# A change to a kernel

A Trainium2 kernel in raw Bass. Each change is traced through the code before it is run; then its result is given, and at the end why.

## The inputs

The reference program's inputs, by name, type and shape:

~~~text
x: float32 [12500, 128]
src: int32 [412500]
dst: int32 [412500]
edge_attr_64: float32 [412500, 64]
L0_gnn_W_in: float32 [128, 128]
L0_gnn_b_in: float32 [128]
L0_gnn_W_out: float32 [128, 128]
L0_gnn_b_out: float32 [128]
L0_gnn_w_ih: float32 [384, 256]
L0_gnn_w_hh: float32 [384, 128]
L0_gnn_b_ih: float32 [384]
L0_gnn_b_hh: float32 [384]
L1_gnn_W1: float32 [320, 128]
L1_gnn_b1: float32 [128]
L1_gnn_W2: float32 [128, 128]
L1_gnn_b2: float32 [128]
L1_gnn_Wa: float32 [64, 1]
L1_gnn_ba: float32 [1]
~~~

## The kernel

This version passes the check below. Parts that the changes do not touch are left out, as marked.

~~~python
import concourse.bass as bass
from concourse import mybir
import numpy as np
F32 = mybir.dt.float32
I32 = mybir.dt.int32
BF16 = mybir.dt.bfloat16
ALU = mybir.AluOpType
ACT = mybir.ActivationFunctionType
AXX = mybir.AxisListType.X
P = 128
N, D, E, BOND = 12500, 128, 412500, 64
NB = -(-N // P)
NPAD = NB * P
LAST = N - (NB - 1) * P
HU, HV = 13, 8
BK = HU * HV
# ... lines 17 to 20 left out
HALF = RING // 2
QUAD = 4
# ... lines 23 to 25 left out
SG = 27
SCOLS = P * SG
assert SCOLS >= SLOTS + RING
HS = SLOTS // 2
SIDE = HS * P
# ... lines 31 to 39 left out
QPS = 5
QSTEPS = HS // HALF
# ... lines 42 to 47 left out
MIX = 16
assert MIX >= HALF + QPS and (QSTEPS + 1) * MIX <= S_COLS
HC, CG = 110, 5
# ... lines 51 to 55 left out
HEAD = 2
# ... lines 57 to 73 left out
TRIO = 3
assert SG % TRIO == 0 and TRIO * P <= 512
GRPS = 4
DEEP = GRPS * HALF
LOOK = 2 * GRPS
# ... lines 79 to 81 left out
class Chain:
    def __init__(self, engine, sem):
        self.engine, self.sem, self.base, self.turn, self.per, self.n = engine, sem, 0, 0, 0, 0
    def loop(self, turn, per):
        self.turn, self.per, self.n = turn, per, 0
    def end(self, turns):
        assert self.n == self.per, (self.n, self.per)
        self.base += turns * self.per
        self.turn, self.per, self.n = 0, 0, 0
# ... lines 91 to 98 left out
    def wait(self, mark=None):
# ... lines 100 to 107 left out
class Core:
    def __init__(self, nc, ins, out):
# ... lines 110 to 118 left out
        self.before = sb("before", [P, P], BF16)
        self.after = sb("after", [P, P], BF16)
        self.ident_b = sb("ident_b", [P, P], BF16)
        self.ones = sb("ones", [P, P], BF16)
        self.ones_f = sb("ones_f", [P, P])
# ... lines 124 to 141 left out
        self.sum_out = self.p3_flat[:, 0:(NB + 1) * (D + 1)].rearrange("p (b d) -> p b d", d=D + 1)
        self.spare = self.p3_flat[:, (NB + 1) * (D + 1):(NB + 1) * XW]
        self.bank = [nc.alloc_psum_tensor(f"bank{n}", [P, 512], F32) for n in range(8)]
# ... lines 145 to 149 left out
        self.edges = [dram("edges_a", [SIDE_ROWS + P, REC]), dram("edges_b", [SIDE_ROWS + P, REC])]
# ... lines 151 to 169 left out
    def sem(self, name):
        self.stage_sems.append(self.nc.alloc_semaphore(name))
        return self.stage_sems[-1]
# ... lines 173 to 180 left out
def load_constants_and_count(c):
# ... lines 182 to 191 left out
    after = scratch[:, 7000:7000 + TT // 2].bitcast(BF16)
# ... lines 193 to 207 left out
    with nc.Block() as block:
# ... lines 209 to 250 left out
        def _(pool):
            pool.memset(raw[:, 1, TT:TT + 1], (1 << 30)).then_inc(s_fill, 1)
            pool.memset(c.ones[:, :], 1.0).then_inc(s_z, 1)
            pool.memset(c.ones_f[:, :], 1.0).then_inc(s_z, 1)
            pool.memset(c.part(spare + REC + D, 8), 0.0).then_inc(s_z, 1)
            pool.memset(c.zeros_b[:, :], 0.0).then_inc(s_z, 1)
            pool.memset(c.acc[:, :, :], 0.0).then_inc(c.s_acc0, 1)
            pool.wait_ge(c.s_acc0, 1)
# ... lines 259 to 299 left out
        def _(pe):
# ... lines 301 to 304 left out
            with pe.Fori(0, HSTEPS // 2) as i:
                for n in range(2):
                    pe.wait_ge(s_dig, 4 * i + 2 * n + 2)
                    for t in range(0, HC, CG):
                        last = nc.tensor.matmul(cross, us[n][:, t:t + CG, :].rearrange("p t d -> p (t d)"),
# ... lines 310 to 315 left out
            for t in range(CG):
                last = nc.tensor.matmul(counts, c.ident[0:CG * HU, t * HU:(t + 1) * HU],
# ... lines 318 to 321 left out
def make_slot_tables(c, jobs, label, scratch):
# ... lines 323 to 331 left out
    with nc.Block() as block:
        @block.sync
        def _(sp):
            for k, (row, slotno, tables, col, limit, shift_by) in enumerate(jobs):
                sg = slotno.shape[1]
                if k:
                    sp.wait_ge(s_made, 4 * k)
                sp.dma_start(cnt, c.cnt_dram[row:row + 1, :].to_broadcast([P, BK])).then_inc(s_in, 16)
                sp.wait_ge(s_made, 4 * k + 4)
                sp.dma_start(c.run_dram[row:row + 1, :], rest[0:1, :]).then_inc(s_out, 16)
                made = (part(576, sg).bitcast(I32), part(640, sg).bitcast(I32), part(512, sg).bitcast(BF16)[:, 0:sg])
                for table, values in zip(tables, made):
                    sp.dma_start(table[:, col:col + P * sg].rearrange("o (p s) -> (o p) s", p=P),
                                 values).then_inc(s_out, 16)
            sp.wait_ge(s_out, 64 * len(jobs))
        @block.vector
        def _(dve):
            step = Chain(dve, s_step)
            step.link(nc.vector.memset(zero, 0.0))
            for k, (row, slotno, tables, col, limit, shift_by) in enumerate(jobs):
# ... lines 352 to 354 left out
                starts, blocks = part(576, sg).bitcast(I32), part(640, sg).bitcast(I32)
# ... lines 356 to 378 left out
S_STARTS, S_BLOCKS, D_STARTS, D_BLOCKS = 0, 32, 64, 96
# ... lines 380 to 400 left out
        def _(sp):
            sp.dma_start(run, c.run_dram[0:1, 0:NB].to_broadcast([TP, NB])).then_inc(s_run, 16)
            sp.wait_ge(s_run, 16)
# ... lines 404 to 427 left out
        def _(pe):
            unsorted = nc.tensor.value_load(c.flag[0:1, 0:1], min_val=0, max_val=E)
            with pe.If(unsorted > 0):
                with pe.Fori(0, TU) as i:
                    for k in range(PT):
                        pe.wait_ge(s_h, i * PT + k + 1)
                        pe.wait_ge(s_pos, i * PT + k)
                        nc.tensor.matmul(ranks, c.before[0:TP, 0:TP], hot, start=True, stop=True)
                        nc.tensor.matmul(totals, c.ones[0:TP, 0:TP], hot, start=True, stop=True).then_inc(s_rank, 1)
# ... lines 437 to 458 left out
def slot_values(c, engine, row, first, n, most=None):
    if most is None:
        most = {S_STARTS: SIDE, D_STARTS: E}.get(row, NB)
    return c.nc.values_load_multi_w_load_instructions(
        c.tab[row:row + 1, bass.ds(first, n)], engines=(engine,), min_val=0, max_val=most,
        skip_runtime_bounds_check_because="make_slot_tables clamps them")[1]
def list_ids_by_slot(c):
# ... lines 466 to 469 left out
    STEPS, W = SG // TRIO, TRIO * P
    area = lambda first, words: c.p3_flat[:, first:first + words]
    starts = area(0, SG).bitcast(I32)
    blocks = area(64, SCOLS // 2).bitcast(BF16)
# ... lines 474 to 490 left out
    with nc.Block() as block:
# ... lines 492 to 508 left out
        def _(pool):
            pool.wait_ge(s_tab, 48)
            for t in range(STEPS):
                if t >= 2:
                    pool.wait_ge(s_cast, t - 1)
                for j in range(TRIO):
                    pool.indirect_dma_start(
                        out=raw[t % 2][:, j * 2 * P:(j + 1) * 2 * P], out_offset=None, in_=runs,
                        in_offset=bass.IndirectOffsetOnAxis(ap=starts[:, t * TRIO + j:t * TRIO + j + 1], axis=0),
                    ).then_inc(s_raw[t % 2], 16)
# ... lines 519 to 558 left out
        def _(pe):
            for t in range(STEPS):
                pe.wait_ge(s_cast, t + 1)
                if t >= 2:
                    pe.wait_ge(s_made, 2 * (t - 1))
                for j in range(TRIO):
                    for k in range(2):
                        last = nc.tensor.transpose(turned[k][t % 2][:, j * P:(j + 1) * P], ids[t % 2][:, j, k, :], c.ident)
                last.then_inc(s_turned, 1)
        @block.scalar
        def _(act):
            for t in range(STEPS):
                act.wait_ge(s_turned, t + 1)
                if t >= 2:
                    act.wait_ge(s_out[t % 2], 16 * (t // 2))
                nc.scalar.copy(lists[t % 2][:, :, DST, :], grouped(turned[1][t % 2])).then_inc(s_dst, 1)
def sum_in_first(c):
    nc = c.nc
    s_tab, s_ready, s_zero, s_go = c.sem("p_tables"), c.sem("p_iota"), c.sem("p_zeroed"), c.sem("p_go")
    s_ids, s_g = c.sems("p_ids_in", LOOK), c.sems("p_gathered", DEEP)
# ... lines 579 to 583 left out
    W = D + 1
    IN_BANKS = ((0, 3), (3, 6), (6, HALF))
    NI, ADDED_0 = len(IN_BANKS), 2 * HALF
    TURNS_P = B_GROUP // LOOK
    gath = c.part(0, DEEP * W).rearrange("p (k r) -> p k r", k=DEEP)
# ... lines 589 to 607 left out
    with nc.Block() as block:
        @block.sync
        def _(sp):
            def load_ids(u, g):
                sp.dma_start(ids[g][:, GATHER:BUCKET + 1, :].rearrange("p f k -> p (f k)"),
                             c.slots_d[:, bass.ds(u, 1), GATHER * HALF:(BUCKET + 1) * HALF]
                             .rearrange("p o w -> p (o w)")).then_inc(s_ids[g], 16)
                sp.dma_start(ids[g][:, BUCKET + 1, :],
                             c.slots_d[:, bass.ds(u + B_GROUP, 1), BUCKET * HALF:(BUCKET + 1) * HALF]
                             .rearrange("p o w -> p (o w)")).then_inc(s_ids[g], 16)
# ... lines 618 to 637 left out
        def _(dve):
            nc.vector.tensor_copy(c.iota_p, c.iota).then_inc(s_ready, 1)
            nc.vector.memset(gath[:, :, D:W], 1.0).then_inc(s_zero, 1)
            nc.vector.memset(c.p3_x[:, NB - 1:NB + 1, :], 0.0).then_inc(s_zero, 1)
            nc.vector.memset(none, 0.0).then_inc(s_zero, 1)
            dve.wait_ge(s_zero, 3)
            dve.wait_ge(s_ready, 1)
            def mark(i, g, ahead=0):
                u = i * LOOK + (LOOK * ahead + g)
                dve.wait_ge(s_ids[g], 32 * i + (32 * ahead + 32))
# ... lines 648 to 655 left out
            def turn(i):
                for g in range(LOOK):
                    u = i * LOOK + g
                    mark(i, (g + 1) % LOOK, ahead=(g + 1) // LOOK)
                    blocks = slot_values(c, mybir.EngineType.DVE, D_BLOCKS, u * HALF, HALF)
                    for r, (a, b) in enumerate(IN_BANKS):
                        dve.wait_ge(s_agg, u * NI + (GRPS * NI + r + 1))
                        for k in range(a, b):
                            to = c.acc[:, bass.ds(blocks[k], 1), :].rearrange("p o d -> p (o d)")
                            dve.wait_ge(s_acc, u * HALF + (k + ADDED_0))
                            nc.vector.tensor_tensor(to, sums[g % 2][r][:, (k - a) * W:(k - a + 1) * W], to,
                                                    ALU.add).then_inc(s_acc, 1)
                    nc.vector.tensor_copy(kept[:, :, bass.ds(u * HALF, HALF)], counted[g % 2]).then_inc(s_kept, 1)
# ... lines 669 to 692 left out
        def _(act):
            act.wait_ge(s_zero, 3)
            act.dma_start(c.p3_x[:, 0:NB - 1, :], c.ins["x"][0:(NB - 1) * P, :].rearrange("(b p) d -> p b d", p=P)).then_inc(s_x, 16)
            act.dma_start(c.p3_x[0:LAST, NB - 1, :], c.ins["x"][(NB - 1) * P:N, :]).then_inc(s_x, 16)
            act.dma_start(c.x_pad[0:N, :], c.ins["x"]).then_inc(c.s_xpad, 16)
            aside = nc.scalar.value_load(c.flag[0:1, 1:2], min_val=0, max_val=E + P)
            for k in range(COPIES):
                rows_k = E // COPIES
                into = c.bond_d[bass.ds(aside + k * rows_k, rows_k), :]
                act.dma_start(into.rearrange("(s a r) b -> a s (r b)", s=STRIPES, r=PACKET),
                              c.ins["bond"][k * rows_k:(k + 1) * rows_k, :].rearrange(
                                  "(s a r) b -> a s (r b)", s=STRIPES, r=PACKET)).then_inc(c.s_copy[k], 16)
            act.wait_ge(s_x, 32)
            act.wait_ge(c.s_xpad, 16)
        @block.gpsimd
        def _(pool):
            pool.wait_ge(s_zero, 3)
            with pool.Fori(0, TURNS_P) as i:
                for g in range(LOOK):
                    u = i * LOOK + g
                    pool.wait_ge(s_ids[g], 32 * i + 32)
                    pool.wait_ge(s_agg, u * NI + NI)
                    pool.sem_inc(s_go, 1)
                    for k in range(HALF):
                        at = g % GRPS * HALF + k
                        pool.indirect_dma_start(
                            out=gath[:, at, 0:D], out_offset=None, in_=c.ins["x"],
                            in_offset=bass.IndirectOffsetOnAxis(ap=ids[g][:, GATHER, k:k + 1].bitcast(I32), axis=0),
                        ).then_inc(s_g[at], 16)
        @block.tensor
        def _(pe):
            pe.sem_inc(s_kept, 2)
            pe.sem_inc(s_agg, GRPS * NI)
            pe.sem_inc(s_acc, ADDED_0)
            pe.wait_ge(s_zero, 3)
# ... lines 728 to 734 left out
            with pe.Fori(0, TURNS_P) as i:
                for g in range(LOOK):
                    u = i * LOOK + g
                    pe.wait_ge(s_hot, u + 1)
                    for r, (a, b) in enumerate(IN_BANKS):
# ... lines 740 to 742 left out
                        for k in range(a, b):
                            at = g % GRPS * HALF + k
                            pe.wait_ge(s_g[at], 32 * i + 16 * (g // GRPS + 1))
                            last = nc.tensor.matmul(sums[g % 2][r][:, (k - a) * W:(k - a + 1) * W], hot[g % 2][:, k, :],
                                                    gath[:, at, :], start=True, stop=True)
                        last.then_inc(s_agg, 1)
# ... lines 749 to 752 left out
            for j in range(-(-TILES // SAME)):
# ... lines 754 to 756 left out
                for t in range(a, b):
                    last = nc.tensor.transpose(c.bank[j % 2][:, (t - a) * BK:(t - a + 1) * BK], tiles[:, t * P:(t + 1) * P],
                                               c.ident[0:BK, 0:BK])
                last.then_inc(s_turned, 1)
def sort_records(c):
# ... lines 762 to 808 left out
    with nc.Block() as block:
        @block.sync
        def _(sp):
            mixed = c.tab[S_BLOCKS:S_BLOCKS + 1, 0:(QSTEPS + 1) * MIX].rearrange("o (u m) -> o u m", m=MIX)
            def load_ids(t, n):
                sp.dma_start(ids[n].rearrange("p g f k -> p g (f k)"),
                             c.slots_d[:, bass.ds(t * GRPS, GRPS), BUCKET * HALF:PLANES * HALF]).then_inc(s_ids[n], 16)
            def load_rows(u, n):
                sp.dma_start(row_w[n][:, :, 0:ROW],
                             c.slot_rows_d[0:1, bass.ds(u * (HALF * ROW) + AHEAD_R * ROW, HALF * ROW)]
                             .rearrange("o (k w) -> o k w", w=ROW).to_broadcast([P, HALF, ROW])).then_inc(s_row[n], 16)
            def load_bonds(u, q):
                starts = slot_values(c, mybir.EngineType.SP, D_STARTS, u * HALF, QUAD)
                for k, start in zip(range(QUAD * q, QUAD * (q + 1)), starts):
                    sp.dma_start(rec[:, k, HEAD:IDS], c.bond_d[bass.ds(start, P), :]).then_inc(s_bond[q], 16)
            load_ids(0, 0)
# ... lines 825 to 834 left out
            sp.dma_start(mixed[:, 0:QSTEPS, 0:HALF],
# ... lines 836 to 838 left out
            for part in range(SPARTS):
                if part:
                    sp.wait_ge(c.s_copy[part + 1], 16)
                with sp.Fori(part * (TURNS_R // SPARTS), (part + 1) * (TURNS_R // SPARTS)) as i:
                    for g in range(LOOK):
                        u = i * LOOK + g
                        sp.wait_ge(s_sc[2 * (g % GRPS)], i * (2 * QUAD * 16) + g // GRPS * (QUAD * 16))
                        load_bonds(u, 2 * (g % GRPS))
                        sp.wait_ge(s_hot, u * 4 + 12)
                        load_rows(u + 2, g % 2)
                        if g % GRPS == 2:
                            sp.wait_ge(s_xv, i * (2 * LONG) + (g // GRPS * 2 * QUADS + XV_0))
                            load_ids(i * 2 + (g // GRPS + 1), (g // GRPS + 1) % 2)
            for n in range(2):
                sp.wait_ge(s_ids[n], 16 * (TURNS_R + (1 if n == 0 else 0)))
                sp.wait_ge(s_row[n], 16 * (GRPS * TURNS_R + 1))
# ... lines 855 to 861 left out
            with nc.allow_non_contiguous_dma(reason="five of sixteen"):
                sp.dma_start(mixed[:, 0:QSTEPS, HALF:HALF + QPS],
                             c.q_tables[1][:, 0:QSTEPS * QPS].rearrange("o (u k) -> o u k", k=QPS)).then_inc(s_tab, 16)
# ... lines 865 to 867 left out
        def _(dve):
# ... lines 869 to 876 left out
            def mark(n, to):
                for k in range(0, HALF, 2):
                    nc.vector.tensor_scalar(hot_t[to][:, k:k + 2, :], locals_[n][:, k:k + 2, :], index, None,
                                            ALU.is_equal).then_inc(s_hot, 1)
            def locate(i, g):
                u, n, t = i * LOOK + g, g % 2, g // GRPS
                dve.wait_ge(s_ids[t], 16 * i + 16)
                if g % GRPS == 0:
# ... lines 885 to 887 left out
                own = [bucket_f[:, g % GRPS * HALF + k:g % GRPS * HALF + k + 1] for k in range(HALF)]
# ... lines 889 to 891 left out
                dve.wait_ge(s_row[n], (16 * GRPS) * i + 16 * (g // 2 + 1))
# ... lines 893 to 911 left out
            with dve.Fori(0, TURNS_R) as i:
                for g in range(LOOK):
                    locate(i, g)
                    dve.wait_ge(s_x, (i * LOOK + g) * 2 + (X_0 - 2))
                    mark(g % 2, (g + 2) % GRPS)
            for n in range(2):
                dve.wait_ge(s_row[n], 16 * (GRPS * TURNS_R + 1))
# ... lines 919 to 925 left out
            for s in range(2):
# ... lines 927 to 936 left out
                starts, blocks, nodes = quads[s]
                nc.vector.tensor_scalar(starts, shift, float(SIDE), None, ALU.min).then_inc(s_made, 1)
                nc.vector.tensor_scalar(blocks, past, float(NB), None, ALU.min).then_inc(s_made, 1)
# ... lines 940 to 942 left out
        def _(pe):
            pe.sem_inc(s_x, X_0)
            pe.sem_inc(s_xv, XV_0)
            pe.wait_ge(s_first, 4)
            def find(i, g, h):
                blocks = slot_values(c, mybir.EngineType.PE, D_BLOCKS, i * (LOOK * HALF) + (HALF * g + QUAD * h), QUAD)
                q = (2 * g + h) % QUADS
                pe.wait_ge(s_xv, i * (2 * LONG) + (2 * (2 * g + h) + 2))
                for j in range(QUAD):
                    x = c.p3_x[:, bass.ds(blocks[j], 1), :].rearrange("p o d -> p (o d)")
                    last = nc.tensor.matmul(found[q][:, j, :], hot_t[g % GRPS][:, QUAD * h + j, :], x, start=True, stop=True,
                                            skip_group_check=True)
                last.then_inc(s_x, 1)
            with pe.Fori(0, TURNS_R) as i:
# ... lines 957 to 961 left out
        def _(act):
            act.wait_ge(s_first, 4)
            def load_bonds(u, q):
                starts = slot_values(c, mybir.EngineType.Activation, D_STARTS, u * HALF + QUAD, QUAD)
                for k, start in zip(range(QUAD * q, QUAD * (q + 1)), starts):
                    act.dma_start(rec[:, k, HEAD:IDS], c.bond_d[bass.ds(start, P), :]).then_inc(s_bond[q], 16)
            def fill(i, g, h):
                q, t = (2 * g + h) % QUADS, g // GRPS
# ... lines 970 to 972 left out
                nc.scalar.copy(both, ids[t][:, g % GRPS, 1:3, QUAD * h:QUAD * (h + 1)]
# ... lines 974 to 980 left out
            for part in range(SPARTS):
                if part:
                    act.wait_ge(c.s_copy[part + 1], 16)
                with act.Fori(part * (TURNS_R // SPARTS), (part + 1) * (TURNS_R // SPARTS)) as i:
                    for g in range(LOOK):
                        if g % GRPS == 0:
                            act.wait_ge(s_ids[g // GRPS], 16 * i + 16)
                        for h in range(2):
                            fill(i, g, h)
                        q = 2 * ((g + 2) % GRPS) + 1
                        act.wait_ge(s_sc[q], i * (2 * QUAD * 16) + (g + 2) // GRPS * (QUAD * 16))
# ... lines 992 to 995 left out
        def _(pool):
            pool.wait_ge(s_first, 4)
            for s in range(2):
                with pool.Fori(s * (TURNS_R // 2), (s + 1) * (TURNS_R // 2)) as i:
                    for n in range(LONG):
                        q = n % QUADS
                        pool.wait_ge(s_pos, i * LONG + (n + 1))
                        pool.wait_ge(s_xv, i * (2 * LONG) + (XV_0 + 2 * n + 2))
                        pool.sem_inc(s_go, 1)
                        for k in range(QUAD * q, QUAD * (q + 1)):
                            pool.indirect_dma_start(
                                out=c.edges[s], out_offset=bass.IndirectOffsetOnAxis(ap=pos[:, k:k + 1], axis=0),
                                in_=rec[:, k, :], in_offset=None).then_inc(s_sc[q], 16)
            for q in range(QUADS):
                pool.wait_ge(s_sc[q], QUAD * 16 * 2 * TURNS_R)
def sum_rest(c):
    nc = c.nc
    s_zero, s_step, s_go = c.sem("s_zeroed"), c.sem("s_steps"), c.sem("s_go")
    TURN_V, s_loc = 4, c.sems("s_locals_in", 4)
    s_ids, s_win, s_g = c.sems("s_ids_in", LOOK), c.sems("s_windows_in", 4), c.sems("s_gathered", DEEP)
# ... lines 1016 to 1025 stand in the diff
    hot_in = c.part(top, 2 * HALF * P).rearrange("p (k b) -> p k b", k=2 * HALF)
    top += 2 * HALF * P
    hot_out = c.part(top, 2 * QPS * QW * P).rearrange("p (k b) -> p k b", k=2 * QPS * QW)
    assert top + 2 * QPS * QW * P <= RINGW
    win = c.spare[:, 0:2 * QPS * QW * WIN].rearrange("p (j k r) -> p j k r", j=2 * QPS, k=QW)
    top = 2 * QPS * QW * WIN
    far = c.spare[:, top:top + (DEEP - NEAR) * W].rearrange("p (k r) -> p k r", k=DEEP - NEAR)
    assert top + (DEEP - NEAR) * W <= (NB + 1) * (XW - D - 1)
    gath = [near[:, k, :] for k in range(NEAR)] + [far[:, k, :] for k in range(DEEP - NEAR)]
    lo_out = c.small[:, 24:24 + QPS * QW]
    ids = [c.small[:, 128 + n * HALF:128 + (n + 1) * HALF] for n in range(LOOK)]
    local = [c.small[:, 256 + n * HALF:256 + (n + 1) * HALF] for n in range(TURN_V)]
    out_bank = [c.bank[0:2], c.bank[2:4]]
    in_bank = c.bank[4:7]
    with nc.Block() as block:
        @block.sync
        def _(sp):
            def load_ids(u, g):
                sp.dma_start(ids[g], c.slots_d[:, bass.ds(u + B_GROUP, 1), GATHER * HALF:(GATHER + 1) * HALF]
                             .rearrange("p o w -> p (o w)")).then_inc(s_ids[g], 16)
            def load_locals(u, n):
                sp.dma_start(local[n], c.slots_d[:, bass.ds(u + B_GROUP, 1), LOCAL * HALF:(LOCAL + 1) * HALF]
                             .rearrange("p o w -> p (o w)")).then_inc(s_loc[n], 16)
            def load_windows(u, g, edges):
                starts = slot_values(c, mybir.EngineType.SP, S_STARTS, u * QPS, QPS)
                for h, (a, b) in enumerate(OUT_BANKS):
                    sp.wait_ge(s_agg_out, u * NO + (h + 1))
                    for j in range(a, b):
# ... lines 1054 to 1086 stand in the diff
                nc.vector.tensor_tensor(hot_in[:, a:b, :], local[g].unsqueeze(2).to_broadcast([P, HALF, P]),
                                        c.iota_p.unsqueeze(1).to_broadcast([P, HALF, P]), ALU.is_equal).then_inc(s_hot_in, 1)
            def prepare_out(i, g, h, ahead=0):
                a, b = OUT_BANKS[h]
                first = g % 2 * QPS
                lo = lo_out[:, a * QW:b * QW]
                dve.wait_ge(s_win[2 * (g % 2) + h], i * (8 * TURN_V * (b - a)) + 16 * (b - a) * (TURN_V // 2 * ahead + g // 2 + 1))
                step.link(nc.vector.tensor_tensor(
                    lo.rearrange("p (j k) -> p j k", k=QW), win[:, first + a:first + b, :, 0],
                    c.blk_s[:, bass.ds(i * (TURN_V * QPS) + ((g + TURN_V * ahead) * QPS + a), b - a)]
                    .unsqueeze(2).to_broadcast([P, b - a, QW]), ALU.subtract))
                nc.vector.tensor_tensor(hot_out[:, (first + a) * QW:(first + b) * QW, :],
                                        lo.unsqueeze(2).to_broadcast([P, (b - a) * QW, P]),
                                        c.iota_p.unsqueeze(1).to_broadcast([P, (b - a) * QW, P]),
                                        ALU.is_equal).then_inc(s_hot_out, 1)
            def add_in(u, blocks):
                for r, (a, b) in enumerate(IN_BANKS):
                    dve.wait_ge(s_agg_in, u * NI + (IN_0 + r + 1))
                    for k in range(a, b):
                        to = c.acc[:, bass.ds(blocks[k], 1), :].rearrange("p o d -> p (o d)")
                        dve.wait_ge(s_acc_in, u * HALF + (ADDED_IN_0 + k))
                        nc.vector.tensor_tensor(to, in_bank[r][:, (k - a) * W:(k - a + 1) * W], to,
                                                ALU.add).then_inc(s_acc_in, 1)
            def add_out(u, g, blocks):
# ... lines 1111 to 1140 stand in the diff
                    for r, (a, b) in enumerate(IN_BANKS):
                        pool.wait_ge(s_agg_in, i * (LOOK * NI) + (NI * g + r + 1))
                        pool.sem_inc(s_go, 1)
                        for k in range(a, b):
                            at = g % GRPS * HALF + k
                            pool.indirect_dma_start(
                                out=gath[at][:, 0:D], out_offset=None, in_=c.ins["x"],
                                in_offset=bass.IndirectOffsetOnAxis(ap=ids[g][:, k:k + 1].bitcast(I32), axis=0),
                            ).then_inc(s_g[at], 16)
        @block.tensor
        def _(pe):
            pe.sem_inc(s_agg_in, IN_0)
# ... lines 1153 to 1159 stand in the diff
                    pe.wait_ge(s_acc_out, u * QPS + b)
                    for j in range(a, b):
                        at = g % 2 * QPS + j
                        for k in range(QW):
                            last = nc.tensor.matmul(out_bank[g % 2][h][:, (j - a) * W:(j - a + 1) * W],
                                                    hot_out[:, at * QW + k, :], win[:, at, k, 2:2 + W],
# ... lines 1166 to 1185 stand in the diff
                                                 c.sem("n_tables_made"), c.sem("n_tables_out"))
    s_in, s_step, s_t, s_tc = c.sems("n_in", XSLOTS), c.sem("n_steps"), c.sem("n_transposed"), c.sem("n_copied")
    s_zero, s_col, s_fold, s_folded = c.sem("n_zeroed"), c.sem("n_bias_in"), c.sem("n_folds"), c.sem("n_folds_copied")
    s_bias, s_biases, s_rc, s_mean = c.sem("n_bias_pieces"), c.sems("n_bias_rows", 3), c.sem("n_counts"), c.sem("n_means")
    s_gate, s_sig, s_pre, s_tanh = c.sem("n_gates"), c.sem("n_sig"), c.sem("n_pre"), c.sem("n_tanh")
    s_y, s_var, s_std, s_h, s_ht, s_htc = c.sem("n_y"), c.sem("n_var"), c.sem("n_std"), c.sem("n_h"), c.sem("n_ht"), c.sem("n_htc")
    s_pq, s_high, s_q, s_rem, s_mid, s_low = (c.sem("n_pq"), c.sem("n_p_high"), c.sem("n_q_copied"), c.sem("n_p_rest"),
                                              c.sem("n_p_mid"), c.sem("n_p_low"))
    s_hout, s_qout = c.sems("n_h_out", 2), c.sems("n_q_out", 2)
    W = D + 1
    top = [0]
    def place(words, part=P, dt=F32):
        top[0] += words
        return c.part(top[0] - words, words)[0:part, :].bitcast(dt)
    xs = [place(D) for _ in range(XSLOTS)]
    m_in, m_out = ([place(D) for _ in range(2)] for _ in range(2))
    m_t = [place(3 * P) for _ in range(2)]
    has_t = [place(P // 2, 9, BF16) for _ in range(2)]
    rz = [place(2 * D) for _ in range(2)]
# ... lines 1205 to 1217 left out
    assert top[0] <= RINGW
# ... lines 1219 to 1228 left out
    assert side[0] <= (NB + 1) * (XW - D - 1)
    FOUR = 4
# ... lines 1231 to 1233 left out
    blocks = lambda g: range(FOUR * g, min(FOUR * (g + 1), NB))
    upto = lambda g: min(FOUR * (g + 1), NB)
    size = lambda g: D * len(blocks(g))
    by_block = lambda ap, g: ap[:, 0:size(g)].rearrange("p (b d) -> p b d", d=D)
    those = lambda ap, g: ap[:, blocks(g).start:blocks(g).stop, :]
# ... lines 1239 to 1243 left out
    with nc.Block() as block:
        @block.sync
        def _(sp):
            sp.wait_ge(s_zero, 4)
# ... lines 1248 to 1259 left out
            def reload(i, j):
                b = i * TURN + j
                sp.wait_ge(s_y, b + 1)
                sp.dma_start(xs[j % XSLOTS], c.x_pad[bass.ds((b + XSLOTS) * P, P), :]).then_inc(s_in[j % XSLOTS], 16)
            with sp.Fori(0, TURNS_N - 1) as i:
# ... lines 1265 to 1268 left out
            def store(rows, g, source, out):
                b = blocks(g)
                sp.dma_start(rows[b.start * P:b.stop * P, :].rearrange("(b p) d -> p b d", p=P),
                             by_block(source[g % 2], g)).then_inc(out[g % 2], 16)
            for g in range(G):
# ... lines 1274 to 1282 left out
                if g == G - 3:
# ... lines 1284 to 1286 left out
                    sp.dma_start(c.tab[S_BLOCKS:S_BLOCKS + 1, :], c.s_tables[2]).then_inc(s_tab, 16)
# ... lines 1288 to 1295 left out
        def _(dve):
            step = Chain(dve, s_step)
            nc.vector.memset(col_in, 0.0).then_inc(s_zero, 1)
            nc.vector.memset(col_out, 0.0).then_inc(s_zero, 1)
            nc.vector.memset(third, 0.0).then_inc(s_zero, 1)
            dve.wait_ge(s_zero, 3)
            nc.vector.memset(third[:, 2:3], 1.0).then_inc(s_zero, 1)
            nc.vector.memset(has, 1.0).then_inc(s_zero, 1)
            step.mark(nc.vector.tensor_scalar(rc_in, c.acc[:, :, D], 1.0, None, ALU.max))
            step.mark(nc.vector.tensor_scalar(rc_out, c.sum_out[:, :, D], 1.0, None, ALU.max))
            dve.wait_ge(s_zero, 5)
            for k, sums in enumerate((c.acc, c.sum_out)):
                nc.vector.tensor_scalar(has[:, :, :, k], sums[:, :, D:W].to_broadcast([P, NB + 1, 3]), 1.0, None,
# ... lines 1309 to 1328 left out
            def gru(i, j):
                n, b, x = j % 2, i * TURN + j, xs[j % XSLOTS]
                y = flat(nodes[:, bass.ds(b, 1), :])
# ... lines 1332 to 1339 left out
                dve.sem_inc(s_go, 1)
                step.link(nc.vector.bn_stats(st, y))
                dve.sem_inc(s_go, 1)
                step.link(nc.vector.bn_aggr(st2, st))
                nc.vector.tensor_copy(flat(mv[:, bass.ds(b, 1), :]), st2).then_inc(s_var, 1)
            with dve.Fori(0, TURNS_N - 1) as i:
# ... lines 1346 to 1348 left out
            step.end(TURNS_N - 1)
# ... lines 1350 to 1357 left out
            def normalise(g):
# ... lines 1359 to 1362 left out
                for k, b in enumerate(blocks(g)):
# ... lines 1364 to 1410 left out
        def _(pe):
            pe.wait_ge(c.s_w, 15 * 16)
            pe.wait_ge(s_zero, 4)
# ... lines 1414 to 1435 left out
            pe.sem_inc(s_tc, 4)
            pe.sem_inc(s_pre, 2)
# ... lines 1438 to 1467 left out
            def transpose(g):
# ... lines 1469 to 1471 left out
                for k in range(len(blocks(g))):
                    last = nc.tensor.transpose(turned[g % 2][:, k * P:(k + 1) * P], h1[g % 2][:, k * D:(k + 1) * D], c.ident)
                last.then_inc(s_ht, 1)
            def products(g):
# ... lines 1476 to 1482 left out
                for k in range(len(blocks(g))):
# ... lines 1484 to 1486 left out
                    last = nc.tensor.matmul(to_q[:, cols], hT[g % 2][:, cols], c.weight(W_1B), start=True, stop=True,
                                            skip_group_check=True)
                last.then_inc(s_pq, 1)
# ... lines 1490 to 1495 left out
        def _(act):
            def scale(b, n):
                act.wait_ge(s_t, b + 1)
                for to, sums, rc in ((m_in[n], c.acc, rc_in), (m_out[n], c.sum_out, rc_out)):
                    nc.scalar.activation(to, flat(sums[:, bass.ds(b, 1), 0:D]), ACT.Copy,
                                         scale=rc[:, bass.ds(b, 1)]).then_inc(s_mean, 1)
# ... lines 1502 to 1506 left out
            act.sem_inc(s_t, 2)
            act.sem_inc(s_gate, 2)
# ... lines 1509 to 1545 left out
def messages(c):
    nc, ins = c.nc, c.ins
    OCTS, PAIR, BANKS_M = 4, 2 * BOND, ((0, 3), (3, 6), (6, HALF))
    s_zero, s_wide, s_ld, s_g = c.sem("m_zeroed"), c.sem("m_wide_in"), c.sems("m_loaded", OCTS), c.sems("m_gathered", OCTS)
# ... lines 1550 to 1558 left out
    gath = [beyond[:, g * HALF * D:(g + 1) * HALF * D].rearrange("p (k d) -> p k d", d=D) for g in range(OCTS)]
# ... lines 1560 to 1581 left out
    def load(engine, engine_type, to, row, m, sem):
        starts = slot_values(c, engine_type, row, m * HALF, HALF, most=SIDE_ROWS)
        for k in range(HALF):
            first_w = k % 2 * HEAD
            engine.dma_start(to[:, k // 2, k % 2 * EW:(k % 2 + 1) * EW],
                             c.edges[row // B_STARTS][bass.ds(starts[k], P), first_w:first_w + EW]).then_inc(sem, 16)
    with nc.Block() as block:
        @block.sync
        def _(sp):
            sp.wait_ge(s_zero, 5)
            sp.sem_inc(s_both, 1)
            for n in range(2):
                sp.dma_start(wide[n * BOND:(n + 1) * BOND, n * D:(n + 1) * D], ins["W1c"]).then_inc(s_wide, 16)
                with nc.allow_non_contiguous_dma(reason="one value per partition"):
                    sp.dma_start(wide_a[n * BOND:(n + 1) * BOND, n:n + 1], ins["Wa"]).then_inc(s_wide, 16)
            with sp.Fori(0, A_LAST - B_FIRST) as j:
                for g in range(OCTS):
                    sp.wait_ge(s_both, j * OCTS + (g + 1))
                    load(sp, mybir.EngineType.SP, other, B_STARTS, j * OCTS + (B_FIRST * OCTS + g), s_alt)
            for g in range(OCTS):
                sp.wait_ge(s_ld[g], ALL * (TURNS_M + 1))
            sp.wait_ge(s_alt, ALL * OCTS * (A_LAST - B_FIRST))
        @block.vector
        def _(dve):
            nc.vector.memset(c.acc[:, :, :], 0.0).then_inc(s_zero, 1)
            nc.vector.memset(c.p3_x[:, NB, :], 0.0).then_inc(s_zero, 1)
            nc.vector.memset(wide, 0.0).then_inc(s_zero, 1)
            nc.vector.memset(wide_a, 0.0).then_inc(s_zero, 1)
            nc.vector.tensor_copy(iota_w, c.iota).then_inc(s_zero, 1)
            dve.wait_ge(s_zero, 5)
# ... lines 1612 to 1617 left out
            def find(i, g, ahead=0, shared=None):
                dve.wait_ge(s_ld[g], ALL * i + ALL * (ahead + 1))
# ... lines 1620 to 1627 left out
            def mark_src(i, g, ahead=0):
                dve.wait_ge(s_lo, i * OCTS + (ahead * OCTS + g + 1))
                nc.vector.tensor_tensor(onehot[g], lo[g].unsqueeze(2).to_broadcast([P, HALF, P]),
                                        iota_w.unsqueeze(1).to_broadcast([P, HALF, P]), ALU.is_equal).then_inc(s_hot, 1)
            def add_gathered(i, g, ahead=0):
                for q in range(2):
                    dve.wait_ge(s_x, i * (2 * OCTS) + (X_0 + 2 * (ahead * OCTS + g) + q + 1))
                    dve.wait_ge(s_g[g], ALL * i + ALL * (ahead + 1))
# ... lines 1636 to 1638 left out
            def add_sums(i, g):
                blocks = slot_values(c, mybir.EngineType.DVE, S_BLOCKS, i * (OCTS * HALF) + g * HALF, HALF)
# ... lines 1641 to 1670 left out
        def _(pool):
            def gather(i, g):
# ... lines 1673 to 1675 left out
                pool.sem_inc(s_go, 1)
                for k in range(HALF):
                    if k == QUAD:
                        pool.wait_ge(s_t, i * OCTS + (T_0 + g + 1))
                        pool.sem_inc(s_go, 1)
# ... lines 1681 to 1683 left out
                    ).then_inc(s_g[g], 16)
# ... lines 1685 to 1689 left out
        def _(pe):
            for sem, first in ((s_x, X_0), (s_t, T_0), (s_tc, TC_0), (s_pre, PRE_0), (s_w, W_0), (s_msg, MSG_0),
                               (s_agg, AGG_0), (s_acc, ACC_0)):
                pe.sem_inc(sem, first)
            pe.wait_ge(s_zero, 5)
            pe.wait_ge(s_wide, 64)
            def transposes(i, g, ahead=0):
# ... lines 1697 to 1703 left out
                for k in range(HALF // 2):
                    last = nc.tensor.transpose(b_bank[:, k, :], edge[g][:, k, HEAD:HEAD + 2 * BOND], c.ident)
                last.then_inc(s_t, 1)
            def products(i, g, ahead=0):
                m, n = ahead * OCTS + g, g % 2
                pe.wait_ge(s_tc, i * (2 * OCTS) + (TC_0 + 2 * m + 2))
                for q in range(2):
                    blocks = slot_values(c, mybir.EngineType.PE, S_BLOCKS, i * (OCTS * HALF) + (m * HALF + QUAD * q), QUAD)
                    pe.wait_ge(s_pre, i * (2 * OCTS) + (PRE_0 + 2 * m - 1 + q))
                    for r in range(2):
# ... lines 1714 to 1716 left out
                        for j in range(2 * r, 2 * r + 2):
                            p = c.p3_x[:, bass.ds(blocks[j], 1), :].rearrange("p o d -> p (o d)")
                            last = nc.tensor.matmul(x_bank[q][:, j * D:(j + 1) * D], hot_t[n][:, QUAD * q + j, :], p,
# ... lines 1720 to 1723 left out
                for pair in range(HALF // 2):
                    last = nc.tensor.matmul(w_bank[:, 2 * pair:2 * pair + 2], bond_t[n][:, pair, :], wide_a, start=True,
                                            stop=True, skip_group_check=True)
                last.then_inc(s_wx, 1)
            def sum_up(i, g):
                for r, (a, b) in enumerate(BANKS_M):
                    pe.wait_ge(s_acc, i * (OCTS * HALF) + (ACC_0 - HALF + g * HALF + b))
                    pe.wait_ge(s_msg, i * (OCTS * HALF) + (MSG_0 + g * HALF + b))
                    for k in range(a, b):
                        last = nc.tensor.matmul(sums[r][:, (k - a) * (D + 1):(k - a + 1) * (D + 1)], onehot[g][:, k, :],
# ... lines 1734 to 1744 left out
        def _(act):
# ... lines 1746 to 1754 left out
            def message(i, g):
# ... lines 1756 to 1760 left out
                for q in range(2):
                    act.wait_ge(s_pre, i * (2 * OCTS) + (PRE_0 + 2 * g + q + 1))
                    for k in range(QUAD * q, QUAD * (q + 1)):
                        nc.scalar.activation(msg[n][:, k, 0:D], gath[g][:, k, :], ACT.Relu,
                                             scale=msg[n][:, k, D:D + 1]).then_inc(s_msg, 1)
# ... lines 1766 to 1787 left out
def finish(c):
    nc = c.nc
    FOUR, CHUNK = 4, 5
# ... lines 1791 to 1806 left out
    blocks = lambda g: range(FOUR * g, min(FOUR * (g + 1), NB))
    upto = lambda g: min(FOUR * (g + 1), NB)
    chunk = lambda k: slice(FOUR * CHUNK * k, min(FOUR * CHUNK * (k + 1), NB))
    with nc.Block() as block:
        @block.sync
        def _(sp):
            for k in range(NB // HB):
                sp.dma_start(y[:, k * HB:(k + 1) * HB, :],
                             c.h_dram[k * HB * P:(k + 1) * HB * P, :].rearrange("(b p) d -> p b d", p=P)).then_inc(s_h[k], 16)
            for k in range(CHUNKS):
                b = chunk(k)
                sp.wait_ge(s_o, b.stop)
                whole = min(b.stop, NB - 1)
                sp.dma_start(c.out[b.start * P:whole * P, :].rearrange("(b p) d -> p b d", p=P),
                             y[:, b.start:whole, :]).then_inc(s_out, 16)
            sp.dma_start(c.out[(NB - 1) * P:N, :], y[0:LAST, NB - 1, :]).then_inc(s_out, 16)
            sp.wait_ge(s_out, 16 * (CHUNKS + 1))
        @block.tensor
        def _(pe):
            def transposes(g):
                if g >= 2:
                    pe.wait_ge(s_tc, g - 1)
                for j, b in enumerate(blocks(g)):
                    last = nc.tensor.transpose(turned[g % 2][:, j * P:(j + 1) * P], c.acc[:, b, 0:D], c.ident)
# ... lines 1831 to 1833 left out
            for g in range(GROUPS_F):
# ... lines 1835 to 1837 left out
                for j, b in enumerate(blocks(g)):
                    last = nc.tensor.matmul(product[g % 4][:, j * D:(j + 1) * D], sums_t[g % 2][:, j * P:(j + 1) * P],
# ... lines 1840 to 1957 left out
~~~

## The check

Each version is built for the chip and then run in the instruction-level simulator with its race detector on. The run must end, and the outputs must be finite and agree with the reference within bounds. A version can fail by a data race, a semaphore race, a deadlock, NaN or inf, wrong values, a read of memory that it has not written, or a refusal by the build. The simulator fills memory that was never written with NaN and refuses most reads of bytes that still belong to an earlier tile. The race detector takes semaphore waits and drains, with what follows from them, as order. Queue order serves between TensorE's matmuls and transposes, except in the row-tile case below; on another engine it does not order a compute instruction's write after an earlier compute instruction's read, whatever the distance. It also counts as data races, when nothing orders them, two engines on one PSUM bank and 32-partition quadrant, reads included; two matmuls from different row tiles of one tiling mode into one bank and quadrant; and two Pool instructions in which different Q7 cores both read or both write the same 16 partitions, the cores being counted from each operand's start partition. A wait on an engine's compute instruction covers its earlier compute instructions. Most reads of SBUF or PSUM bytes last written under another tensor's name are refused, padding included.

## Change 1, to the kernel above

~~~diff
--- before.py
+++ after.py
@@ -1016,10 +1016,14 @@
     s_hot_in, s_hot_out = c.sem("s_hot_in"), c.sem("s_hot_out")
     s_agg_in, s_agg_out, s_acc_in, s_acc_out = (c.sem("s_in_summed"), c.sem("s_out_summed"), c.sem("s_in_added"),
                                                 c.sem("s_out_added"))
-    W, AHEAD = D + 1, 5
+    s_blank = c.sem("s_blanked")
+    W, AHEAD, LEAD = D + 1, 5, 4
     IN_BANKS, OUT_BANKS = ((0, 3), (3, 6), (6, HALF)), ((0, 3), (3, QPS))
     NI, NO = len(IN_BANKS), len(OUT_BANKS)
-    IN_0, OUT_0, ADDED_IN_0, ADDED_OUT_0 = GRPS * NI, 2 * NO, HALF, 2 * QPS
+    OUT_0, ADDED_IN_0, ADDED_OUT_0, HOT_0 = 2 * NO, HALF, 2 * QPS, 2
+    IN_0 = GRPS * NI
+    TURNS_S = QSTEPS // TURN_V
+    assert LEAD == TURN_V and TURNS_S * TURN_V == QSTEPS
     NEAR = 26
     near = c.part(0, NEAR * W).rearrange("p (k r) -> p k r", k=NEAR)
     top = NEAR * W
@@ -1054,33 +1058,29 @@
                         sp.dma_start(win[:, g * QPS + j, :, :],
                                      edges[bass.ds(starts[j], QUADROWS), IDS:REC].rearrange("(p k) r -> p k r", k=QW)
                                      ).then_inc(s_win[2 * g + h], 16)
+            load_locals(0, 0)
             for g in range(AHEAD):
                 load_ids(g, g)
-            for n in range(TURN_V):
-                load_locals(n, n)
             for n, edges in enumerate(c.edges):
                 with sp.Fori(n * (QSTEPS // 2 // LOOK), (n + 1) * (QSTEPS // 2 // LOOK)) as i:
                     for g in range(LOOK):
-                        u = i * LOOK + g
-                        load_windows(u, g % 2, edges)
-                        sp.wait_ge(s_agg_in, u * NI + (IN_0 - (LOOK - AHEAD - 1) * NI))
-                        load_ids(u + AHEAD, (g + AHEAD) % LOOK)
-                        sp.wait_ge(s_hot_in, u + 1)
-                        load_locals(u + TURN_V, g % TURN_V)
-            for k in range(2):
-                load_windows(QSTEPS + k, k, c.edges[1])
+                        v, last = i * LOOK + g, (g - 3) % GRPS * HALF + HALF - 1
+                        load_windows(v, g % 2, edges)
+                        sp.wait_ge(s_hot_in, v)
+                        load_locals(v + 1, (g + 1) % TURN_V)
+                        sp.wait_ge(s_g[last], i * (16 * LOOK // GRPS) + 16 * ((g - 3) // GRPS + 1))
+                        load_ids(v + AHEAD, (g + AHEAD) % LOOK)
             for g in range(LOOK):
                 sp.wait_ge(s_ids[g], 16 * (QSTEPS // LOOK + (1 if g < AHEAD else 0)))
             for n in range(TURN_V):
-                sp.wait_ge(s_loc[n], 16 * (QSTEPS // TURN_V + 1))
+                sp.wait_ge(s_loc[n], 16 * (QSTEPS // TURN_V + (1 if n == 0 else 0)))
         @block.vector
         def _(dve):
             step = Chain(dve, s_step)
             nc.vector.memset(near[:, :, D:W], 1.0).then_inc(s_zero, 1)
             nc.vector.memset(far[:, :, D:W], 1.0).then_inc(s_zero, 1)
-            nc.vector.memset(c.sum_out, 0.0).then_inc(s_zero, 1)
             nc.vector.tensor_copy(c.iota_p, c.iota).then_inc(s_zero, 1)
-            dve.wait_ge(s_zero, 4)
+            dve.wait_ge(s_zero, 3)
             def prepare_in(i, g, ahead=0):
                 a, b = g % 2 * HALF, (g % 2 + 1) * HALF
                 dve.wait_ge(s_loc[g], 16 * i + (16 * ahead + 16))
@@ -1111,30 +1111,50 @@
                 for h, (a, b) in enumerate(OUT_BANKS):
                     dve.wait_ge(s_agg_out, u * NO + (OUT_0 + h + 1))
                     for j in range(a, b):
-                        to = c.sum_out[:, bass.ds(blocks[HALF + j], 1), :].rearrange("p o d -> p (o d)")
+                        to = c.sum_out[:, bass.ds(blocks[j], 1), :].rearrange("p o d -> p (o d)")
                         dve.wait_ge(s_acc_out, u * QPS + (ADDED_OUT_0 + j))
                         nc.vector.tensor_tensor(to, out_bank[g % 2][h][:, (j - a) * W:(j - a + 1) * W], to,
                                                 ALU.add).then_inc(s_acc_out, 1)
+            def blocks_in(u):
+                return slot_values(c, mybir.EngineType.DVE, S_BLOCKS, u * MIX, HALF)
+            def blocks_out(v):
+                return slot_values(c, mybir.EngineType.DVE, S_BLOCKS, v * MIX + HALF, QPS)
+            def turn(i, g, most=QSTEPS):
+                u = i * TURN_V + g
+                add_in(u, blocks_in(u))
+                if g + LEAD < most:
+                    add_out(u + LEAD, g, blocks_out(u + LEAD))
+                for h in range(NO):
+                    if g + LEAD + 2 < most:
+                        prepare_out(i, (g + LEAD + 2) % TURN_V, h, (g + LEAD + 2) // TURN_V)
+                if g + 2 < most:
+                    prepare_in(i, (g + 2) % TURN_V, (g + 2) // TURN_V)
             for g in range(2):
+                prepare_in(0, g)
                 for h in range(NO):
                     prepare_out(0, g, h)
-                prepare_in(0, g)
-            with dve.Fori(0, QSTEPS // TURN_V) as i:
+            dve.wait_ge(s_blank, 1)
+            for v in range(LEAD):
+                add_out(v, v, blocks_out(v))
+                for h in range(NO):
+                    prepare_out(0, (v + 2) % TURN_V, h, (v + 2) // TURN_V)
+            with dve.Fori(0, TURNS_S - 2) as i:
                 step.loop(i, TURN_V * NO)
                 for g in range(TURN_V):
-                    u, g2, ahead = i * TURN_V + g, (g + 2) % TURN_V, (g + 2) // TURN_V
-                    blocks = slot_values(c, mybir.EngineType.DVE, S_BLOCKS, u * MIX, HALF + QPS)
-                    add_in(u, blocks)
-                    add_out(u, g, blocks)
-                    for h in range(NO):
-                        prepare_out(i, g2, h, ahead)
-                    prepare_in(i, g2, ahead)
-            step.end(QSTEPS // TURN_V)
+                    turn(i, g)
+            step.end(TURNS_S - 2)
+            for i in range(TURNS_S - 2, TURNS_S):
+                for g in range(TURN_V):
+                    turn(i, g, QSTEPS - i * TURN_V)
             dve.wait_ge(s_acc_in, HS + ADDED_IN_0)
             dve.wait_ge(s_acc_out, QSTEPS * QPS + ADDED_OUT_0)
+        @block.scalar
+        def _(act):
+            nc.scalar.activation(c.sum_out.rearrange("p b d -> p (b d)"),
+                                 c.ones_f[:, 0:1].to_broadcast([P, (NB + 1) * W]), ACT.Copy, scale=0.0).then_inc(s_blank, 1)
+            act.wait_ge(s_blank, 1)
         @block.gpsimd
         def _(pool):
-            pool.wait_ge(s_zero, 4)
             with pool.Fori(0, QSTEPS // LOOK) as i:
                 for g in range(LOOK):
                     pool.wait_ge(s_ids[g], 16 * i + 16)
@@ -1153,7 +1173,8 @@
             pe.sem_inc(s_agg_out, OUT_0)
             pe.sem_inc(s_acc_in, ADDED_IN_0)
             pe.sem_inc(s_acc_out, ADDED_OUT_0)
-            pe.wait_ge(s_zero, 4)
+            pe.sem_inc(s_hot_in, HOT_0)
+            pe.wait_ge(s_zero, 3)
             def sum_out(u, g):
                 for h, (a, b) in enumerate(OUT_BANKS):
                     pe.wait_ge(s_hot_out, u * NO + (h + 1))
@@ -1166,20 +1187,26 @@
                                                     start=(k == 0), stop=(k == QW - 1))
                     last.then_inc(s_agg_out, 1)
             def sum_in(i, g):
-                u = i * LOOK + g
-                pe.wait_ge(s_hot_in, u + 1)
+                u = i * TURN_V + g
+                pe.wait_ge(s_hot_in, u + (HOT_0 + 1))
                 for r, (a, b) in enumerate(IN_BANKS):
                     pe.wait_ge(s_acc_in, u * HALF + b)
                     for k in range(a, b):
-                        pe.wait_ge(s_g[g % GRPS * HALF + k], 16 * (LOOK // GRPS) * i + 16 * (g // GRPS + 1))
+                        pe.wait_ge(s_g[g * HALF + k], 16 * i + 16)
                         last = nc.tensor.matmul(in_bank[r][:, (k - a) * W:(k - a + 1) * W], hot_in[:, g % 2 * HALF + k, :],
-                                                gath[g % GRPS * HALF + k], start=True, stop=True)
+                                                gath[g * HALF + k], start=True, stop=True)
                     last.then_inc(s_agg_in, 1)
-            sum_out(0, 0)
-            with pe.Fori(0, QSTEPS // LOOK) as i:
-                for g in range(LOOK):
+            for v in range(LEAD + 1):
+                sum_out(v, v)
+            with pe.Fori(0, TURNS_S - 2) as i:
+                for g in range(TURN_V):
                     sum_in(i, g)
-                    sum_out(i * LOOK + (g + 1), (g + 1) % LOOK)
+                    sum_out(i * TURN_V + (g + LEAD + 1), g + LEAD + 1)
+            for i in range(TURNS_S - 2, TURNS_S):
+                for g in range(TURN_V):
+                    sum_in(i, g)
+                    if i * TURN_V + g + LEAD + 1 < QSTEPS:
+                        sum_out(i * TURN_V + (g + LEAD + 1), g + LEAD + 1)
 def node_update(c):
     nc, ins = c.nc, c.ins
     s_go, s_tab, s_cnt, s_list, s_made, s_put = (c.sem("go3"), c.sem("n_tables"), c.sem("n_counts_in"), c.sem("n_list_steps"),
~~~

### Trace

1. The hunks in order.
 - Setup: new semaphore `s_blank`; `LEAD = 4`, `HOT_0 = 2`, `TURNS_S`; `IN_0 = 12`, `OUT_0 = 4`, `ADDED_IN_0 = 8`, `ADDED_OUT_0 = 10` keep their values.
 - SP: `load_locals(0, 0)` alone before the loop; per step v it loads windows v, waits on `s_hot_in`, loads locals v+1, waits on `s_g[last]`, loads ids v+5; the two extra window loads are gone.
 - DVE: the memset of `c.sum_out` is gone and `s_zero` is awaited at 3; `add_out` indexes `blocks[j]`; new `turn`, prologue of four `add_out`, peeled last two turns.
 - ACT: writes `c.sum_out` with zero. Pool: loses its `s_zero` wait.
 - PE: adds `HOT_0` to `s_hot_in`; runs `sum_out` five steps ahead; turns of four.

2. `c.sum_out` is now written by ACT: `ACT.Copy` of `c.ones_f[:, 0:1]` broadcast, `scale=0.0`. Pool filled `ones_f` with 1.0, so the result is 0. The operands are SBUF and legal for ScalarE. DVE has `dve.wait_ge(s_blank, 1)` before the first `add_out`. That closes the first read.

3. Pool without the `s_zero` wait: gathers write `gath[at][:, 0:D]`, while the memsets write `[:, :, D:W]`. The columns are disjoint, and PE still waits `s_zero` at 3 before reading both. DVE makes exactly three increments: near, far and iota. Closed.

4. PE prologue: `sum_out(v, v)` for v = 0 to 4 waits `s_acc_out` at 5v + b. With 10 preset, v = 2 needs all the matching adds of step 0 and v = 4 those of step 2. DVE's prologue gives `add_out` 0 to 3, and the windows for 0 to 5 are prepared on the way: after `add_out(v)` comes step v+2. Hot slot v%2 is overwritten only after `add_out(v)` has waited on `s_agg_out`, so PE has read it. The PE prologue runs, provided SP delivers windows 0 to 5.

5. SP first trips. Windows v need `s_agg_out` at 2v + h + 1, which with 4 preset means `sum_out(v-2)`. Then `sp.wait_ge(s_hot_in, v)`.
 - v = 0 needs 0; v = 1 and v = 2 need 1 and 2, met by PE's preset.
 - v = 3 needs 3, so one `prepare_in`; v = 4 needs 4, so two.
 - v = 5 needs 5, so three.
 The locals slot agrees: `load_locals(6, 2)` at v = 5 replaces step 2's locals, which `prepare_in` of step 2 reads.
 The `s_g[last]` wait at v = 0 to 2 is 0, since (g-3)//4 + 1 = 0; at v = 3 it is 16 on `s_g[7]`, gather 0. Gathers 0 to 3 need only the 12 preset in `s_agg_in`, so these waits are met. At v = 5, after the `s_hot_in` wait, gather 2 would be needed, also free.

6. Does DVE produce that third `prepare_in` before it needs windows that SP has not yet loaded? The prologue calls `prepare_in(0, g)` for g = 0 and 1 only, each with one `.then_inc(s_hot_in, 1)`. After the prologue `s_hot_in` is 2 + 2 = 4. Step 2's `prepare_in` is the last act of `turn(0, 0)`.

7. `turn(0, 0)` by hand:
 - `add_in(0, ...)` waits `s_agg_in` at 13 to 15. PE's `sum_in(0, 0)` needs `s_hot_in` at 3 and the gathers; both come.
 - `add_out(4, 0, ...)` waits `s_agg_out` at 13 and 14, so `sum_out(4)`; it comes.
 - `prepare_out(i, (0 + 6) % 4 = 2, h, 6 // 4 = 1)` waits `s_win[2 * (2 % 2) + h]` at 16(b-a)(2·1 + 2//2 + 1) = 64(b-a). For h = 0 that is 192 on `s_win[0]`. Each load into window slot 0 adds 48, and these loads are v = 0, 2, 4, 6. The fourth, v = 6, is needed.
 - only afterwards `prepare_in(i, 2, 0)`, which would bring `s_hot_in` to 5.

8. SP issues `load_windows(6, ...)` only in trip v = 6, after passing v = 5's `sp.wait_ge(s_hot_in, 5)`. No other printed line raises `s_win`, since the extra loads after the loop have been removed, and nothing else raises `s_hot_in`. PE's preset is 2, given once. So SP at v = 5 waits for DVE's third `prepare_in`, and DVE waits before it for SP's windows of v = 6. In the former code `prepare_out` also stood before `prepare_in`, but it looked only two steps ahead and the locals were loaded four steps ahead after the windows; the lead of six windows is what closes this cycle.

9. Can another engine break it? PE after its prologue runs `sum_in(0, 0)`, then `sum_out(5)`, whose hot matrix was prepared in DVE's prologue and whose bank is freed by `add_out(3)`. It then goes to `sum_in(0, 1)` with `s_hot_in` at 4, met. Next `sum_out(6)` waits `s_hot_out` at 13, which DVE cannot give. Pool runs ahead until its agg or ids waits. ACT has finished. Nothing increments either semaphore.

10. Remaining places. `s_hot_in` takes PE's `sem_inc` of 2 and DVE's first increment with no order between them: `prepare_in(0, 0)` waits only for SP's unguarded locals load. SP's wait for 1 at v = 1 can therefore be met by either. This is a possible semaphore race, harmless to the data because at v = 1 and 2 no slot is reused. `load_ids(v + AHEAD)` relies on the last of eight gathers alone; the DMA page of the Trainium skill says DMAs on one queue are not ordered in their writes. The indices of the peeled turns stay below `QSTEPS`.

11. Weighing: the cycle of steps 7 and 8 does not depend on timing. DVE stands at the windows of step 6 and SP at `s_hot_in` 5 on every schedule. The unordered preset of `s_hot_in` is the rival, as a report that could come earlier, but whether it is reported is less certain. The forecast is a deadlock.

Verdict before the run: it deadlocks (chance of passing: 3 in 100).

### Result

The version failed with a semaphore race.

~~~text
SemaphoreRace: SP (I-23611) waits for semaphore $159 s_hot_in >= 1, which can be met by PE (I-13045) (incremented it to 2) and also by DVE (I-10609) (incremented it to 3), DVE (I-10619) (incremented it to 4): on hardware the wait may pass after either.
~~~

## Trying a fix

Step 10 found this: PE's 2 is the preset `HOT_0`, and DVE's 3 and 4 are the two prologue `prepare_in`. DVE must preset first, before its own increments. The deadlock of steps 7 and 8 would follow, so `turn` must call `prepare_in` before `prepare_out`.

~~~diff
--- before.py
+++ after.py
@@ -1078,4 +1078,5 @@
         def _(dve):
             step = Chain(dve, s_step)
+            dve.sem_inc(s_hot_in, HOT_0)
             nc.vector.memset(near[:, :, D:W], 1.0).then_inc(s_zero, 1)
             nc.vector.memset(far[:, :, D:W], 1.0).then_inc(s_zero, 1)
@@ -1125,9 +1126,9 @@
                 if g + LEAD < most:
                     add_out(u + LEAD, g, blocks_out(u + LEAD))
+                if g + 2 < most:
+                    prepare_in(i, (g + 2) % TURN_V, (g + 2) // TURN_V)
                 for h in range(NO):
                     if g + LEAD + 2 < most:
                         prepare_out(i, (g + LEAD + 2) % TURN_V, h, (g + LEAD + 2) // TURN_V)
-                if g + 2 < most:
-                    prepare_in(i, (g + 2) % TURN_V, (g + 2) // TURN_V)
             for g in range(2):
                 prepare_in(0, g)
@@ -1174,5 +1175,4 @@
             pe.sem_inc(s_acc_in, ADDED_IN_0)
             pe.sem_inc(s_acc_out, ADDED_OUT_0)
-            pe.sem_inc(s_hot_in, HOT_0)
             pe.wait_ge(s_zero, 3)
             def sum_out(u, g):
~~~

All increments of `s_hot_in` now come from DVE in its own order, so each count has one meaning. `prepare_in(u + 2)` now precedes the wait for windows u+6, which lets SP pass step u+5; `add_in(u)` has already freed that `hot_in` slot. The totals stay the same. The main risks are the single `s_g[last]` wait guarding eight index reads, and the unprinted `Chain` methods in the peeled turns. A pass is likely. Chance of passing: 82 in 100.

The patched version passed the check.

The run confirms that the two edits together pass; neither was tested alone, and the patched version was not run on a chip. The patch cures the race and keeps the lead of `sum_out`. Two words in the cause are too strong. "DVE must preset first": PE could keep the preset if DVE first waited for `s_hot_in` at 2. "`turn` must call": a different preset and locals schedule could also let SP pass.

## Why change 1 failed

A wait needs one meaning for the count it asks for. By the check's rule, an increment that a `wait_ge` did not count is safe when it is ordered after the wait, or after the increments that the wait counted. Before the change `s_hot_in` had no preset, and every increment came from DVE in its own order.

By the code, only the checker objects to this race: a late preset makes SP's waits stricter, so no locals slot is overwritten early.

The second fault has its own rule. A consumer that looks six windows ahead must first give the signal that lets the producer reach them. The former code looked two steps ahead, so its order of `prepare_out` before `prepare_in` closed no cycle.

The trace in hindsight. Step 10 saw the cause: "SP's wait for 1 at v = 1 can therefore be met by either". Step 11 then misranked it: "whether it is reported is less certain". The check lists a semaphore race as a failure beside the data race, and does not ask for damaged data; step 10 had called the race harmless to the data, and step 11 gives no reason for its doubt.

Order should also have decided. The wait at v = 1 comes before the one at v = 5, so SP meets the racing wait on every schedule before it reaches the predicted stop.

The deadlock arithmetic of steps 6 to 8 recounts correctly: 2 + 2 = 4 against 5, and 192 on `s_win[0]` against three loads of 48. By the code it stands in the failing version, though no run showed it. The patched version has neither fault: its third `prepare_in` brings the count to 5 before DVE waits for windows 6.

To carry over. When a preset of a semaphore is issued by one engine and counted up by another, check whether an early wait can be met by either, and rank that ahead of a deadlock whose blocked wait comes later on the same engine, even where the data would be safe.
